# A change to a kernel

A Trainium2 kernel in raw Bass for eight cores. Each change is traced through the code before it is run; then its result is given, and at the end why.

## The inputs

From the reference program:

~~~python
kernel_name = 'mk_prb_d1_jaxref_1024_3d6b6d'
def setup_inputs(seed: int = 0):
    np.random.seed(seed)
    _w = jnp.asarray
    def _L0_attn_setup():
        import jax, jax.numpy as jnp
        import numpy as np
        D_K = 128
        key = jax.random.key(seed)
        ks = jax.random.split(key, 5)
        B, T, D = (4, 2048, 1024)
        scale = 0.02
        return {'x': jax.random.normal(ks[0], (B, T, D), dtype=jnp.float32), 'Wq': jax.random.normal(ks[1], (D, D_K), dtype=jnp.float32) * scale, 'Wk': jax.random.normal(ks[2], (D, D_K), dtype=jnp.float32) * scale, 'Wv': jax.random.normal(ks[3], (D, D_K), dtype=jnp.float32) * scale, 'Wo': jax.random.normal(ks[4], (D_K, D), dtype=jnp.float32) * scale}
    _L0_attn_in = _L0_attn_setup()
    def _L0_ffn_setup():
        import jax, jax.numpy as jnp
        import numpy as np
        B, S, D_MODEL, D_FF = (4, 2048, 1024, 4096)
        def _quantum_transform(hidden, theta, w_real, w_imag):
            imag = w_imag * jnp.sin(theta + hidden * 0.1)
            quantum_phase = jnp.cos(theta) * w_real + jnp.sin(theta) * w_imag
            return hidden + quantum_phase * imag * 0.1
        key = jax.random.key(seed)
        ks = jax.random.split(key, 8)
        return {'x': jax.random.normal(ks[0], (B, S, D_MODEL), dtype=jnp.float32), 'W1': jax.random.normal(ks[1], (D_MODEL, D_FF), dtype=jnp.float32) * (1.0 / np.sqrt(D_MODEL)), 'b1': jnp.zeros((D_FF,), dtype=jnp.float32), 'quantum_phases': jax.random.normal(ks[2], (D_FF,), dtype=jnp.float32) * (2.0 * np.pi), 'quantum_weights_real': jax.random.normal(ks[3], (D_FF,), dtype=jnp.float32) * 0.1, 'quantum_weights_imag': jax.random.normal(ks[4], (D_FF,), dtype=jnp.float32) * 0.1, 'W2': jax.random.normal(ks[5], (D_FF, D_MODEL), dtype=jnp.float32) * (1.0 / np.sqrt(D_FF)), 'b2': jnp.zeros((D_MODEL,), dtype=jnp.float32)}
    _L0_ffn_in = _L0_ffn_setup()
    _d = {
        "L0_attn_x": _L0_attn_in["x"],
        "L0_attn_Wq": _L0_attn_in["Wq"],
        "L0_attn_Wk": _L0_attn_in["Wk"],
        "L0_attn_Wv": _L0_attn_in["Wv"],
        "L0_attn_Wo": _L0_attn_in["Wo"],
        "L0_ffn_W1": _L0_ffn_in["W1"],
        "L0_ffn_b1": _L0_ffn_in["b1"],
        "L0_ffn_quantum_phases": _L0_ffn_in["quantum_phases"],
        "L0_ffn_quantum_weights_real": _L0_ffn_in["quantum_weights_real"],
        "L0_ffn_quantum_weights_imag": _L0_ffn_in["quantum_weights_imag"],
        "L0_ffn_W2": _L0_ffn_in["W2"],
        "L0_ffn_b2": _L0_ffn_in["b2"],
    }
    _x0 = _d["L0_attn_x"]
    _d["L0_attn_x"] = jax.random.normal(jax.random.fold_in(jax.random.key(seed), 1), (16, 2048, 1024), dtype=_x0.dtype)
    del _x0
    return _d
~~~

## The kernel

This version passes the check below.

~~~python
import math
import numpy as np
import ml_dtypes
from contextlib import ExitStack
import concourse.bass as bass
import concourse.mybir as mybir
from concourse.bass_utils import run_bass_kernel_spmd
F32 = mybir.dt.float32
BF16 = mybir.dt.bfloat16
AF = mybir.ActivationFunctionType
ALU = mybir.AluOpType
AX = mybir.AxisListType
NCORE = 8
T = 2048
D = 1024
DK = 128
DFF = 4096
NSEQ = 2
NTOK = NSEQ * T
NCD = D // 128
NCF = DFF // 128
GT = 256
NG = NTOK // GT
GPS = T // GT
QSCALE = float(DK) ** -0.5
LNEPS = 1e-5
LAG = 4
NRB = 6
PIECES = (2, 2, 2, 2, 4, 4, 4, 4, 4, 4)
NPIECE = len(PIECES)
FIRST = [sum(PIECES[:p]) for p in range(NPIECE)]
PIECE_OF = [p for p in range(NPIECE) for _ in range(PIECES[p])]
MAGIC = 1.5 * 2.0 ** 23
PI_HI = 3.140625
PI_LO = math.pi - PI_HI
class Queue:
    def __init__(self, sem):
        self.sem = sem
        self.count = 0
        self.items = []
        self.passed = {}
    def after(self, *tokens):
        for tok in tokens:
            if tok is None:
                continue
            sem, value = tok
            if self.passed.get(sem.name, 0) >= value:
                continue
            self.passed[sem.name] = value
            self.items.append(lambda e, sem=sem, value=value: e.wait_ge(sem, value))
    def do(self, fn):
        self.items.append(fn)
    def mark(self, fn):
        self.count += 1
        self.items.append(lambda e: fn(e).then_inc(self.sem, 1))
        return (self.sem, self.count)
    def run(self, engine):
        for fn in self.items:
            fn(engine)
class Landing:
    def __init__(self, sem):
        self.sem = sem
        self.n = 0
    def start(self, queue, fn):
        self.n += 16
        queue.do(lambda e: fn(e).then_inc(self.sem, 16))
        return (self.sem, self.n)
def build_nc():
    nc = bass.Bass("TRN2", target_bir_lowering=False)
    def dram(name, shape, dt=F32, kind="ExternalInput"):
        return nc.dram_tensor(name, shape, dt, kind=kind).ap()
    x_in = dram("x", [NTOK, D])
    w1 = dram("w1", [D * DFF])
    w2 = dram("w2", [DFF * D])
    wqkv = dram("wqkv", [128, 3 * NCD * DK])
    wo = dram("wo", [DK, D])
    fpar = dram("fpar", [128, 4 * NCF])
    b2rep = dram("b2rep", [128, D])
    maskd = dram("maskd", [128, 128], BF16)
    idn = dram("idn", [128, 128], BF16)
    fcst = dram("fcst", [128, 8])
    out = dram("out", [NTOK, D], kind="ExternalOutput")
    with ExitStack() as ctx:
        def sbuf(name, shape, dt=F32):
            return ctx.enter_context(nc.sbuf_tensor(name, shape, dt))
        def psum(name, shape, dt=F32):
            return ctx.enter_context(nc.psum_tensor(name, shape, dt))
        def sem(name):
            return ctx.enter_context(nc.semaphore(name))
        W1_sb = sbuf("W1_sb", [128, NCD * DFF], BF16)
        W2_sb = sbuf("W2_sb", [128, NCF * D], BF16)
        Wqkv_sb = sbuf("Wqkv_sb", [128, 3 * NCD * DK], BF16)
        Wq_sb, Wk_sb, Wv_sb = (Wqkv_sb[:, i * NCD * DK:(i + 1) * NCD * DK]
                               for i in range(3))
        Wo_sb = sbuf("Wo_sb", [128, D], BF16)
        b2_sb = sbuf("b2_sb", [128, D])
        fp_sb = sbuf("fp_sb", [128, 4 * NCF])
        Rp_sb = sbuf("Rp_sb", [128, NCF])
        ph_sb = sbuf("ph_sb", [128, NCF])
        idn_sb = sbuf("idn_sb", [128, 128], BF16)
        mask_sb = sbuf("mask_sb", [128, 128], BF16)
        fc_sb = sbuf("fc_sb", [128, 8])
        X = [sbuf(f"X{i}", [128, D]) for i in range(5)]
        xn_tm = sbuf("xn_tm", [128, D], BF16)
        xn = [sbuf(f"xn{i}", [128, NCD * GT], BF16) for i in range(3)]
        Q_fm = sbuf("Q_fm", [128, GT], BF16)
        K_fm = sbuf("K_fm", [128, T], BF16)
        V_tm = sbuf("V_tm", [128, T], BF16)
        lg = sbuf("lg", [128, T])
        pr = sbuf("pr", [128, T], BF16)
        pT = sbuf("pT", [128, T], BF16)
        diag = sbuf("diag", [128, 128], BF16)
        o_fm = [sbuf(f"o_fm{i}", [128, GT], BF16) for i in range(2)]
        rb = [sbuf(f"rb{i}", [128, GT], BF16) for i in range(NRB)]
        ss = [sbuf(f"ss{i}", [128, GT], BF16) for i in range(2)]
        u2 = [sbuf(f"u2{i}", [128, GT]) for i in range(2)]
        bn = [sbuf(f"bn{i}", [128, 12]) for i in range(2)]
        mv = [sbuf(f"mv{i}", [128, 2]) for i in range(2)]
        rs = [sbuf(f"rs{i}", [128, 2]) for i in range(2)]
        mx = sbuf("mx", [128, 8])
        sm = [sbuf(f"sm{i}", [128, 2]) for i in range(2)]
        psO = [psum(f"psO{i}", [128, 512]) for i in range(4)]
        psW = [psum(f"psW{i}", [128, 512]) for i in range(2)]
        psA = [psum(f"psA{i}", [128, 512]) for i in range(2)]
        pe = Queue(sem("s_pe"))
        dve = Queue(sem("s_dve"))
        act = Queue(sem("s_act"))
        pool = Queue(sem("s_pool"))
        sp = Queue(sem("s_sp"))
        land = lambda name: Landing(sem(name))
        l_const = land("l_const")
        l_idn = land("l_idn")
        l_mask = land("l_mask")
        l_b2 = land("l_b2")
        l_fc = land("l_fc")
        l_w1 = [land(f"l_w1_{i}") for i in range(NPIECE)]
        l_w2 = [land(f"l_w2_{i}") for i in range(NPIECE)]
        l_wqkv = land("l_wqkv")
        l_wo = land("l_wo")
        l_x = [land(f"l_x{i}") for i in range(5)]
        l_o = [[land(f"l_o{i}{h}") for h in range(2)] for i in range(5)]
        t_x = {}
        def load_x(tile, buf, *free):
            sp.after(*free)
            t_x[tile] = l_x[buf].start(sp, lambda e: e.dma_start(
                X[buf][:], x_in[tile * 128:(tile + 1) * 128, :]))
        load_x(0, 0)
        load_x(1, 1)
        load_x(2, 2)
        load_x(3, 3)
        t_const = l_const.start(act, lambda e: e.dma_start(fp_sb[:], fpar))
        t_fc = l_fc.start(act, lambda e: e.dma_start(fc_sb[:], fcst))
        t_idn = l_idn.start(act, lambda e: e.dma_start(idn_sb[:], idn))
        t_w1, t_w2 = {}, {}
        def load_w1(p):
            cols = NCD * PIECES[p] * 128
            src = w1[FIRST[p] * 128 * D:FIRST[p] * 128 * D + 128 * cols].rearrange(
                "(p c) -> p c", p=128)
            dst = W1_sb[:, FIRST[p] * D:FIRST[p] * D + cols]
            t_w1[p] = l_w1[p].start(pool, lambda e: e.dma_start(dst, src))
        def load_w2(p):
            cols = PIECES[p] * D
            src = w2[FIRST[p] * 128 * D:FIRST[p] * 128 * D + 128 * cols].rearrange(
                "(p c) -> p c", p=128)
            dst = W2_sb[:, FIRST[p] * D:FIRST[p] * D + cols]
            t_w2[p] = l_w2[p].start(pool, lambda e: e.dma_start(dst, src))
        def w1_block(c, k):
            p = PIECE_OF[c]
            at = FIRST[p] * D + (k * PIECES[p] + c - FIRST[p]) * 128
            return W1_sb[:, at:at + 128]
        load_w1(0)
        load_w2(0)
        load_w1(1)
        load_w2(1)
        b1c = fp_sb[:, 0:NCF]
        thc = fp_sb[:, NCF:2 * NCF]
        wrc = fp_sb[:, 2 * NCF:3 * NCF]
        wic = fp_sb[:, 3 * NCF:4 * NCF]
        tmp = [lg[:, i * NCF:(i + 1) * NCF] for i in range(6)]
        act.do(lambda e: e.preload_act_table_set("trig_and_small"))
        dve.after(t_const)
        k0 = dve.mark(lambda e: e.tensor_scalar(
            tmp[0], thc, 1.0 / math.pi, MAGIC, ALU.mult, ALU.add))
        dve.after(k0)
        k1 = dve.mark(lambda e: e.tensor_scalar(
            tmp[0], tmp[0], MAGIC, None, ALU.subtract))
        dve.after(k1)
        k2 = dve.mark(lambda e: e.scalar_tensor_tensor(
            tmp[1], tmp[0], -PI_HI, thc, ALU.mult, ALU.add))
        dve.after(k2)
        k3 = dve.mark(lambda e: e.scalar_tensor_tensor(
            tmp[1], tmp[0], -PI_LO, tmp[1], ALU.mult, ALU.add))
        act.after(k3, t_fc)
        act.do(lambda e: e.activation(tmp[2], tmp[1], AF.Sin))
        t_sc = act.mark(lambda e: e.activation(
            tmp[3], tmp[1], AF.Sin, bias=fc_sb[:, 0:1]))
        def phases():
            dve.after(t_sc)
            k4 = dve.mark(lambda e: e.tensor_tensor(tmp[4], tmp[3], wrc, ALU.mult))
            k5 = dve.mark(lambda e: e.tensor_tensor(tmp[5], tmp[2], wic, ALU.mult))
            dve.after(k5)
            k6 = dve.mark(lambda e: e.tensor_tensor(tmp[4], tmp[4], tmp[5], ALU.add))
            dve.after(k6)
            t_rp = dve.mark(lambda e: e.scalar_tensor_tensor(
                Rp_sb[:], tmp[4], 0.1, wic, ALU.mult, ALU.mult))
            t_ph = dve.mark(lambda e: e.scalar_tensor_tensor(
                ph_sb[:], b1c, 0.1, tmp[1], ALU.mult, ALU.add))
            return t_rp, t_ph
        bank_no = [0]
        bank_free = [None, None]
        def take_bank():
            b = bank_no[0] % 2
            bank_no[0] += 1
            return b, bank_free[b]
        t_xn = {}
        xn_buf = [g % 3 for g in range(NG)]
        t_tm_free = {}
        f1_done = {}
        ln_ix = [0]
        def ln_stats(tile, buf):
            i = ln_ix[0] % 2
            ln_ix[0] += 1
            dve.after(t_x[tile])
            dve.do(lambda e: e.bn_stats(bn[i][:, 0:6], X[buf][:, 0:512]))
            t = dve.mark(lambda e: e.bn_stats(bn[i][:, 6:12], X[buf][:, 512:1024]))
            dve.after(t)
            t = dve.mark(lambda e: e.bn_aggr(mv[i][:], bn[i][:]))
            pool.after(t)
            t = pool.mark(lambda e: e.tensor_scalar(
                rs[i][:, 0:1], mv[i][:, 1:2], LNEPS, None, ALU.add))
            pool.after(t, t_fc)
            t = pool.mark(lambda e: e.tensor_tensor(
                rs[i][:, 1:2], rs[i][:, 0:1], fc_sb[:, 1:2], ALU.pow))
            return i, t
        def ln_norm(buf, st, tm, tm_key):
            i, t = st
            dve.after(t, t_tm_free.get(tm_key))
            return dve.mark(lambda e: e.tensor_scalar(
                tm, X[buf][:], mv[i][:, 0:1], rs[i][:, 1:2],
                ALU.subtract, ALU.mult))
        def ln_transpose(tile, tm, tm_key, t_norm):
            g, tt = divmod(tile, 2)
            b, free = take_bank()
            ps = psA[b][:].bitcast(BF16)
            pe.after(t_norm, t_idn, free)
            for k in range(NCD):
                fn = lambda e, k=k: e.transpose(
                    ps[:, k * 128:(k + 1) * 128], tm[:, k * 128:(k + 1) * 128],
                    idn_sb[:])
                if k < NCD - 1:
                    pe.do(fn)
            t = pe.mark(fn)
            t_tm_free[tm_key] = t
            dve.after(t, f1_done[g - 3] if g >= 3 else None)
            dst = xn[xn_buf[g]][:].rearrange("p (k n) -> p k n", k=NCD)[
                :, :, tt * 128:(tt + 1) * 128]
            t_xn[g, tt] = bank_free[b] = dve.mark(lambda e: e.tensor_copy(
                dst, ps.rearrange("p (k n) -> p k n", k=NCD)))
        t_q, t_k, t_v = {}, {}, {}
        def qk(g):
            b, free = take_bank()
            xg = xn[xn_buf[g]]
            pe.after(t_xn[g, 0], t_xn[g, 1], t_wqkv, free)
            for col, w in ((0, Wq_sb), (GT, Wk_sb)):
                for k in range(NCD):
                    fn = lambda e, k=k, col=col, w=w: e.matmul(
                        psA[b][:, col:col + GT], w[:, k * DK:(k + 1) * DK],
                        xg[:, k * GT:(k + 1) * GT], start=(k == 0),
                        stop=(k == NCD - 1), skip_group_check=True)
                    if col == 0 or k < NCD - 1:
                        pe.do(fn)
            t = pe.mark(fn)
            pos = (g % GPS) * GT
            act.after(t)
            t_q[g] = act.mark(lambda e: e.activation(
                Q_fm[:], psA[b][:, 0:GT], AF.Copy, scale=QSCALE))
            t_k[g] = bank_free[b] = act.mark(lambda e: e.copy(
                K_fm[:, pos:pos + GT], psA[b][:, GT:2 * GT]))
        def vv(g):
            b, free = take_bank()
            xg = xn[xn_buf[g]]
            pe.after(t_wqkv, free)
            for tt in range(2):
                for k in range(NCD):
                    fn = lambda e, k=k, tt=tt: e.matmul(
                        psA[b][:, tt * 128:(tt + 1) * 128],
                        xg[:, k * GT + tt * 128:k * GT + (tt + 1) * 128],
                        Wv_sb[:, k * DK:(k + 1) * DK], start=(k == 0),
                        stop=(k == NCD - 1), skip_group_check=True)
                    if tt == 0 or k < NCD - 1:
                        pe.do(fn)
            t = pe.mark(fn)
            pos = (g % GPS) * GT
            act.after(t)
            t_v[g] = bank_free[b] = act.mark(lambda e: e.copy(
                V_tm[:, pos:pos + GT], psA[b][:, 0:GT]))
        state = {"exp": None, "pt": None}
        t_max, t_exp, t_diag, t_pt, t_o = {}, {}, {}, {}, {}
        wo_done = {}
        seg_w = lambda J, si: min((J % 16 + 1) * 128 - si * 512, 512)
        n_seg = lambda J: (J % 16) // 4 + 1
        def logits(J, si):
            g, half = divmod(J, 2)
            w = seg_w(J, si)
            last = si == n_seg(J) - 1
            b, free = take_bank()
            pe.after(t_q[g], t_k[g], t_mask, t_idn, free)
            fn = lambda e: e.matmul(
                psA[b][:, 0:w], Q_fm[:, half * 128:(half + 1) * 128],
                K_fm[:, si * 512:si * 512 + w], start=True, stop=not last,
                skip_group_check=True)
            if last:
                pe.do(fn)
                fn = lambda e: e.matmul(
                    psA[b][:, w - 128:w], idn_sb[:], mask_sb[:], start=False,
                    stop=True, skip_group_check=True)
            t = pe.mark(fn)
            dve.after(t, state["exp"])
            t = dve.mark(lambda e: e.tensor_scalar(
                lg[:, si * 512:si * 512 + w], psA[b][:, 0:w], 1.0, None,
                ALU.mult, ALU.max, accum_out=mx[:, si:si + 1]))
            bank_free[b] = t
            if last:
                dve.after(t)
                t_max[J] = dve.mark(lambda e: e.tensor_reduce(
                    mx[:, 4:5], mx[:, 0:si + 1], AX.X, ALU.max, negate=True))
        def expo(J):
            n = (J % 16 + 1) * 128
            act.do(lambda e: e.preload_act_table_set("exp_and_others"))
            act.after(t_max[J], state["pt"])
            state["exp"] = t_exp[J] = act.mark(lambda e: e.activation(
                pr[:, 0:n], lg[:, 0:n], AF.Exp, bias=mx[:, 4:5],
                accum_out=sm[J % 2][:, 0:1]))
            act.do(lambda e: e.preload_act_table_set("trig_and_small"))
            dve.after(t_exp[J])
            t = dve.mark(lambda e: e.reciprocal(sm[J % 2][:, 1:2], sm[J % 2][:, 0:1]))
            dve.after(t, state["pt"])
            t_diag[J] = dve.mark(lambda e: e.tensor_scalar(
                diag[:], idn_sb[:], sm[J % 2][:, 1:2], None, ALU.mult))
        def probs_t(J, si):
            w = seg_w(J, si)
            b, free = take_bank()
            pe.after(t_diag[J], free)
            for c in range(w // 128):
                fn = lambda e, c=c: e.matmul(
                    psA[b][:, c * 128:(c + 1) * 128],
                    pr[:, si * 512 + c * 128:si * 512 + (c + 1) * 128],
                    diag[:], start=True, stop=True, skip_group_check=True)
                if c < w // 128 - 1:
                    pe.do(fn)
            state["pt"] = t = pe.mark(fn)
            dve.after(t)
            t_pt[J, si] = bank_free[b] = dve.mark(lambda e: e.tensor_copy(
                pT[:, si * 512:si * 512 + w], psA[b][:, 0:w]))
        def weighted(J):
            g, half = divmod(J, 2)
            qi = J % 16
            b, free = take_bank()
            pe.after(t_pt[J, n_seg(J) - 1], t_v[g], free)
            for c in range(qi + 1):
                fn = lambda e, c=c: e.matmul(
                    psA[b][:, 0:128], V_tm[:, c * 128:(c + 1) * 128],
                    pT[:, c * 128:(c + 1) * 128], start=(c == 0),
                    stop=(c == qi), skip_group_check=True)
                if c < qi:
                    pe.do(fn)
            t = pe.mark(fn)
            act.after(t, wo_done[g - 2] if g >= 2 else None)
            t_o[J] = bank_free[b] = act.mark(lambda e: e.copy(
                o_fm[g % 2][:, half * 128:(half + 1) * 128], psA[b][:, 0:128]))
        passes = [(0, 0, 6, False), (1, 0, 10, False), (0, 6, 18, True),
                  (1, 10, 24, True), (0, 18, 32, False), (1, 24, 32, False)]
        passes += [(g, 0, NCF, True) for g in range(2, NG)]
        units = [(g, c, c == a, c == b - 1, b == NCF, c == b - 1 and attn)
                 for g, a, b, attn in passes for c in range(a, b)]
        NU = len(units)
        t_sin, t_stt, t_relu, t_f2 = {}, {}, {}, {}
        bank_out = [None] * 4
        res = {}
        t_res = {}
        def f1(u):
            g, c = units[u][:2]
            xg = xn[xn_buf[g]]
            pe.after(t_w1[PIECE_OF[c]], t_xn[g, 0], t_xn[g, 1], t_stt.get(u - 2))
            for k in range(NCD):
                fn = lambda e, k=k: e.matmul(
                    psW[u % 2][:, 0:GT],
                    w1_block(c, k),
                    xg[:, k * GT:(k + 1) * GT], start=(k == 0),
                    stop=(k == NCD - 1), skip_group_check=True)
                if k < NCD - 1:
                    pe.do(fn)
            t = pe.mark(fn)
            f1_done[g] = t
            act.after(t, t_ph, t_stt.get(u - 2))
            t_sin[u] = act.mark(lambda e: e.activation(
                ss[u % 2][:], psW[u % 2][:, 0:GT], AF.Sin, scale=0.1,
                bias=ph_sb[:, c:c + 1]))
            dve.after(t_sin[u], t_rp, t_relu.get(u - 2))
            t_stt[u] = dve.mark(lambda e: e.scalar_tensor_tensor(
                u2[u % 2][:], ss[u % 2][:], Rp_sb[:, c:c + 1],
                psW[u % 2][:, 0:GT], ALU.mult, ALU.add))
        def relu(u):
            c = units[u][1]
            act.after(t_stt[u], t_f2.get(u - NRB))
            t_relu[u] = act.mark(lambda e: e.activation(
                rb[u % NRB][:], u2[u % 2][:], AF.Relu, bias=b1c[:, c:c + 1]))
        def evict(g, i, done):
            tt, h = divmod(i, 2)
            xt = X[res[g][tt]]
            dve.after(done, t_res[g][tt])
            bank_out[i] = dve.mark(lambda e: e.tensor_tensor(
                xt[:, h * 512:(h + 1) * 512], psO[i][:],
                xt[:, h * 512:(h + 1) * 512], ALU.add))
            return bank_out[i]
        def store(g, i, t):
            tt, h = divmod(i, 2)
            buf = res[g][tt]
            tile = 2 * g + tt
            sp.after(t)
            return l_o[buf][h].start(sp, lambda e: e.dma_start(
                out[tile * 128:(tile + 1) * 128, h * 512:(h + 1) * 512],
                X[buf][:, h * 512:(h + 1) * 512]))
        later = {}
        x_free = []
        def f2(u, slot):
            g, c, first, last, final, attn = units[u]
            pe.after(t_relu[u], t_w2[PIECE_OF[c]])
            if attn:
                pe.after(t_wo, t_o[2 * g], t_o[2 * g + 1])
                for i in range(4):
                    tt, h = divmod(i, 2)
                    fn = lambda e, i=i, tt=tt, h=h: e.matmul(
                        psO[i][:], o_fm[g % 2][:, tt * 128:(tt + 1) * 128],
                        Wo_sb[:, h * 512:(h + 1) * 512], start=False,
                        stop=False, skip_group_check=True)
                    if i < 3:
                        pe.do(fn)
                wo_done[g] = pe.mark(fn)
            done = []
            for i in range(4):
                tt, h = divmod(i, 2)
                if first:
                    pe.after(bank_out[i])
                fn = lambda e, i=i, tt=tt, h=h: e.matmul(
                    psO[i][:], rb[u % NRB][:, tt * 128:(tt + 1) * 128],
                    W2_sb[:, c * D + h * 512:c * D + (h + 1) * 512],
                    start=first, stop=last, skip_group_check=True)
                if last or i == 3:
                    done.append(pe.mark(fn))
                else:
                    pe.do(fn)
            t_f2[u] = done[-1]
            if last:
                def finish(pair):
                    for i in pair:
                        t = evict(g, i, done[i])
                        if final:
                            t = store(g, i, t)
                            if i % 2 == 1:
                                buf = res[g][i // 2]
                                x_free.append((buf, (
                                    (l_o[buf][0].sem, l_o[buf][0].n), t)))
                finish((0, 1))
                later.setdefault(slot + 1, []).append(lambda: finish((2, 3)))
        plan = {}
        def at(slot, fn):
            plan.setdefault(slot, []).append(fn)
        ln_state = {}
        def take_x(tile):
            buf, free = x_free.pop(0)
            load_x(tile, buf, *free)
            return buf
        def plan_ln(g):
            base = 32 * (g - 2)
            a, b = 2 * g, 2 * g + 1
            def load(tile):
                ln_state[tile] = 4 if tile == 4 else take_x(tile)
            def stats(tile):
                ln_state[tile] = (ln_state[tile], ln_stats(tile, ln_state[tile]))
            def norm(tile):
                buf, st = ln_state[tile]
                t = ln_norm(buf, st, xn_tm[:], "tm")
                ln_state[tile] = t
                x_free.append((buf, (t,)))
            def trans(tile):
                ln_transpose(tile, xn_tm[:], "tm", ln_state[tile])
            if a != 4:
                at(base + 6, lambda: load(a))
            else:
                ln_state[a] = 4
            at(base + 12, lambda: stats(a))
            at(base + 14, lambda: norm(a))
            at(base + 15, lambda: load(b))
            at(base + 21, lambda: stats(b))
            at(base + 24, lambda: trans(a))
            at(base + 26, lambda: norm(b))
            at(base + 28, lambda: trans(b))
        def plan_tile(J, l0, e0, t0, p0):
            for si in range(n_seg(J)):
                at(l0 + si, lambda si=si: logits(J, si))
                at(t0 + si, lambda si=si: probs_t(J, si))
            at(e0, lambda: expo(J))
            at(p0, lambda: weighted(J))
        def plan_att(g):
            base = 32 * (g - 1)
            at(base + 4, lambda: qk(g))
            at(base + 4, lambda: vv(g))
            plan_tile(2 * g, base + 6, base + 10, base + 13, base + 18)
            plan_tile(2 * g + 1, base + 14, base + 19, base + 22, base + 27)
        def plan_res(g):
            base = 32 * g
            def load(tt):
                res.setdefault(g, []).append(take_x(2 * g + tt))
            def bias(tt):
                buf = res[g][tt]
                pool.after(t_x[2 * g + tt], t_b2)
                t = pool.mark(lambda e: e.tensor_tensor(
                    X[buf][:], X[buf][:], b2_sb[:], ALU.add))
                t_res.setdefault(g, []).append(t)
            for tt in range(2):
                at(base + 16 + 2 * tt, lambda tt=tt: load(tt))
                at(base + 22 + 2 * tt, lambda tt=tt: bias(tt))
        def residual_in_place(tile, t_norm):
            g, tt = divmod(tile, 2)
            res.setdefault(g, []).append(tile)
            pool.after(t_norm, t_b2)
            t = pool.mark(lambda e: e.tensor_tensor(
                X[tile][:], X[tile][:], b2_sb[:], ALU.add))
            t_res.setdefault(g, []).append(t)
        tms = [(xn_tm[:], "tm"), (pr[:, 0:D], "p0"), (pr[:, D:2 * D], "p1"),
               (lg[:, 1024:1536].bitcast(BF16), "lg")]
        sts, norms = {}, {}
        sts[0] = ln_stats(0, 0)
        t_rp, t_ph = phases()
        sts[1] = ln_stats(1, 1)
        load_w1(2)
        load_w2(2)
        def norm(tile):
            norms[tile] = ln_norm(tile, sts[tile], *tms[tile])
        norm(0)
        norm(1)
        ln_transpose(0, *tms[0], norms[0])
        ln_transpose(1, *tms[1], norms[1])
        sp.after(norms[1])
        load_x(4, 4)
        t_mask = l_mask.start(sp, lambda e: e.dma_start(mask_sb[:], maskd))
        t_b2 = l_b2.start(sp, lambda e: e.dma_start(b2_sb[:], b2rep))
        for tile in (2, 3):
            sts[tile] = ln_stats(tile, tile)
        load_w1(3)
        load_w2(3)
        t_wqkv = l_wqkv.start(pool, lambda e: e.dma_start(Wqkv_sb[:], wqkv))
        load_w1(4)
        load_w2(4)
        t_wo = l_wo.start(pool, lambda e: e.dma_start(Wo_sb[:], wo))
        for p in range(5, NPIECE):
            load_w1(p)
            load_w2(p)
        at(0, lambda: norm(2))
        at(1, lambda: norm(3))
        at(2, lambda: ln_transpose(2, *tms[2], norms[2]))
        at(4, lambda: ln_transpose(3, *tms[3], norms[3]))
        def first_attention():
            state["exp"] = t_rp
            dve.after(t_tm_free["lg"], t_ph)
            state["pt"] = t_tm_free["p1"]
            act.after(t_tm_free["p0"])
        for tile in range(4):
            at(6 + tile, lambda tile=tile: residual_in_place(tile, norms[tile]))
        at(18, lambda: qk(0))
        at(19, lambda: vv(0))
        at(20, first_attention)
        plan_tile(0, 20, 21, 23, 24)
        plan_tile(1, 22, 25, 27, 28)
        at(27, lambda: qk(1))
        at(28, lambda: vv(1))
        plan_tile(2, 29, 30, 32, 33)
        plan_tile(3, 31, 34, 36, 37)
        for g in range(2, NG):
            plan_ln(g)
            plan_att(g)
            plan_res(g)
        for slot in range(NU + LAG + 1):
            if slot < NU:
                f1(slot)
                if slot >= 1:
                    relu(slot - 1)
            elif slot == NU:
                relu(NU - 1)
            for fn in later.pop(slot, []):
                fn()
            for fn in plan.pop(slot, []):
                fn()
            if 0 <= slot - LAG < NU:
                f2(slot - LAG, slot)
        for buf in range(5):
            for h in range(2):
                if l_o[buf][h].n:
                    sp.after((l_o[buf][h].sem, l_o[buf][h].n))
        with nc.Block() as block:
            @block.sync
            def _(e):
                sp.run(e)
            @block.gpsimd
            def _(e):
                pool.run(e)
            @block.vector
            def _(e):
                dve.run(e)
            @block.scalar
            def _(e):
                act.run(e)
            @block.tensor
            def _(e):
                pe.run(e)
    return nc
def kernel(L0_attn_x, L0_attn_Wq, L0_attn_Wk, L0_attn_Wv, L0_attn_Wo,
           L0_ffn_W1, L0_ffn_b1, L0_ffn_quantum_phases,
           L0_ffn_quantum_weights_real, L0_ffn_quantum_weights_imag,
           L0_ffn_W2, L0_ffn_b2):
    f32 = lambda a: np.ascontiguousarray(np.asarray(a, dtype=np.float32))
    x = f32(L0_attn_x)
    wq, wk, wv, wo = f32(L0_attn_Wq), f32(L0_attn_Wk), f32(L0_attn_Wv), f32(L0_attn_Wo)
    w1, w2 = f32(L0_ffn_W1), f32(L0_ffn_W2)
    b2 = f32(L0_ffn_b2)
    def by_piece(w, axes):
        return np.concatenate([np.ascontiguousarray(
            w(slice(128 * FIRST[p], 128 * (FIRST[p] + PIECES[p]))).transpose(axes)
        ).reshape(-1) for p in range(NPIECE)])
    w1r = by_piece(lambda f: w1[:, f].reshape(NCD, 128, -1), (1, 0, 2))
    w2r = by_piece(lambda f: w2[f].reshape(-1, 128, D), (1, 0, 2))
    rows = lambda w: w.reshape(NCD, 128, DK).transpose(1, 0, 2).reshape(128, NCD * DK)
    wqkv = np.ascontiguousarray(np.concatenate([rows(wq), rows(wk), rows(wv)], axis=1))
    per_feat = lambda a: f32(a).reshape(NCF, 128).T
    fpar = np.ascontiguousarray(np.concatenate(
        [per_feat(L0_ffn_b1), per_feat(L0_ffn_quantum_phases),
         per_feat(L0_ffn_quantum_weights_real),
         per_feat(L0_ffn_quantum_weights_imag)], axis=1))
    b2rep = np.ascontiguousarray(np.broadcast_to(b2.reshape(1, D), (128, D)))
    maskd = np.where(np.triu(np.ones((128, 128), dtype=bool), k=1),
                     np.float32(-1e9), np.float32(0.0)).astype(ml_dtypes.bfloat16)
    idn = np.eye(128, dtype=ml_dtypes.bfloat16)
    fcst = np.zeros((128, 8), dtype=np.float32)
    fcst[:, 0] = math.pi / 2
    fcst[:, 1] = -0.5
    nc = build_nc()
    in_maps = []
    for i in range(NCORE):
        xc = np.ascontiguousarray(x[NSEQ * i:NSEQ * (i + 1)].reshape(NTOK, D))
        in_maps.append({
            "x": xc, "w1": w1r, "w2": w2r, "wqkv": wqkv, "wo": wo,
            "fpar": fpar, "b2rep": b2rep, "maskd": maskd, "idn": idn, "fcst": fcst,
        })
    res = run_bass_kernel_spmd(nc, in_maps, core_ids=list(range(NCORE)))
    outs = [r["out"].reshape(NSEQ, T, D) for r in res.results]
    return np.ascontiguousarray(np.concatenate(outs, axis=0))
~~~

## The check

Each version is built for the chip and then run in the instruction-level simulator with its race detector on. The run must end, and the outputs must be finite and agree with the reference within bounds. A version can fail by a data race, a semaphore race, a deadlock, NaN or inf, wrong values, a read of memory that it has not written, or a refusal by the build. The simulator fills memory that was never written with NaN and refuses most reads of bytes that still belong to an earlier tile.

## Change 1, to the kernel above

~~~diff
--- before.py
+++ after.py
@@ -24,8 +24,8 @@
 GPS = T // GT
 QSCALE = float(DK) ** -0.5
 LNEPS = 1e-5
-LAG = 4
-NRB = 6
+LAG = 5
+NRB = 12
 PIECES = (2, 2, 2, 2, 4, 4, 4, 4, 4, 4)
 NPIECE = len(PIECES)
 FIRST = [sum(PIECES[:p]) for p in range(NPIECE)]
@@ -93,7 +93,6 @@
         Wq_sb, Wk_sb, Wv_sb = (Wqkv_sb[:, i * NCD * DK:(i + 1) * NCD * DK]
                                for i in range(3))
         Wo_sb = sbuf("Wo_sb", [128, D], BF16)
-        b2_sb = sbuf("b2_sb", [128, D])
         fp_sb = sbuf("fp_sb", [128, 4 * NCF])
         Rp_sb = sbuf("Rp_sb", [128, NCF])
         ph_sb = sbuf("ph_sb", [128, NCF])
@@ -131,7 +130,7 @@
         l_const = land("l_const")
         l_idn = land("l_idn")
         l_mask = land("l_mask")
-        l_b2 = land("l_b2")
+        l_b2 = [land(f"l_b2_{i}") for i in range(5)]
         l_fc = land("l_fc")
         l_w1 = [land(f"l_w1_{i}") for i in range(NPIECE)]
         l_w2 = [land(f"l_w2_{i}") for i in range(NPIECE)]
@@ -349,8 +348,8 @@
                 if c < w // 128 - 1:
                     pe.do(fn)
             state["pt"] = t = pe.mark(fn)
-            dve.after(t)
-            t_pt[J, si] = bank_free[b] = dve.mark(lambda e: e.tensor_copy(
+            act.after(t)
+            t_pt[J, si] = bank_free[b] = act.mark(lambda e: e.copy(
                 pT[:, si * 512:si * 512 + w], psA[b][:, 0:w]))
         def weighted(J):
             g, half = divmod(J, 2)
@@ -368,11 +367,11 @@
             act.after(t, wo_done[g - 2] if g >= 2 else None)
             t_o[J] = bank_free[b] = act.mark(lambda e: e.copy(
                 o_fm[g % 2][:, half * 128:(half + 1) * 128], psA[b][:, 0:128]))
-        passes = [(0, 0, 6, False), (1, 0, 10, False), (0, 6, 18, True),
-                  (1, 10, 24, True), (0, 18, 32, False), (1, 24, 32, False)]
-        passes += [(g, 0, NCF, True) for g in range(2, NG)]
-        units = [(g, c, c == a, c == b - 1, b == NCF, c == b - 1 and attn)
-                 for g, a, b, attn in passes for c in range(a, b)]
+        passes = [(0, 0, 6), (1, 0, 10), (0, 6, 18), (1, 10, 24), (0, 18, 32),
+                  (1, 24, 32)]
+        passes += [(g, 0, NCF) for g in range(2, NG)]
+        units = [(g, c, c == a, c == b - 1, b == NCF)
+                 for g, a, b in passes for c in range(a, b)]
         NU = len(units)
         t_sin, t_stt, t_relu, t_f2 = {}, {}, {}, {}
         bank_out = [None] * 4
@@ -396,20 +395,23 @@
             t_sin[u] = act.mark(lambda e: e.activation(
                 ss[u % 2][:], psW[u % 2][:, 0:GT], AF.Sin, scale=0.1,
                 bias=ph_sb[:, c:c + 1]))
-            dve.after(t_sin[u], t_rp, t_relu.get(u - 2))
+            if u >= 1:
+                relu(u - 1)
+            dve.after(t_sin[u], t_rp)
             t_stt[u] = dve.mark(lambda e: e.scalar_tensor_tensor(
                 u2[u % 2][:], ss[u % 2][:], Rp_sb[:, c:c + 1],
                 psW[u % 2][:, 0:GT], ALU.mult, ALU.add))
         def relu(u):
             c = units[u][1]
-            act.after(t_stt[u], t_f2.get(u - NRB))
-            t_relu[u] = act.mark(lambda e: e.activation(
-                rb[u % NRB][:], u2[u % 2][:], AF.Relu, bias=b1c[:, c:c + 1]))
-        def evict(g, i, done):
+            dve.after(t_stt[u], t_f2.get(u - NRB))
+            t_relu[u] = dve.mark(lambda e: e.tensor_scalar(
+                rb[u % NRB][:], u2[u % 2][:], b1c[:, c:c + 1], 0.0,
+                ALU.add, ALU.max))
+        def evict(g, i, done, final):
             tt, h = divmod(i, 2)
             xt = X[res[g][tt]]
-            dve.after(done, t_res[g][tt])
-            bank_out[i] = dve.mark(lambda e: e.tensor_tensor(
+            dve.after(done, t_res[g][tt] if final else None)
+            partial[g, i] = bank_out[i] = dve.mark(lambda e: e.tensor_tensor(
                 xt[:, h * 512:(h + 1) * 512], psO[i][:],
                 xt[:, h * 512:(h + 1) * 512], ALU.add))
             return bank_out[i]
@@ -421,48 +423,49 @@
             return l_o[buf][h].start(sp, lambda e: e.dma_start(
                 out[tile * 128:(tile + 1) * 128, h * 512:(h + 1) * 512],
                 X[buf][:, h * 512:(h + 1) * 512]))
-        later = {}
         x_free = []
-        def f2(u, slot):
-            g, c, first, last, final, attn = units[u]
-            pe.after(t_relu[u], t_w2[PIECE_OF[c]])
-            if attn:
-                pe.after(t_wo, t_o[2 * g], t_o[2 * g + 1])
-                for i in range(4):
-                    tt, h = divmod(i, 2)
-                    fn = lambda e, i=i, tt=tt, h=h: e.matmul(
-                        psO[i][:], o_fm[g % 2][:, tt * 128:(tt + 1) * 128],
-                        Wo_sb[:, h * 512:(h + 1) * 512], start=False,
-                        stop=False, skip_group_check=True)
-                    if i < 3:
-                        pe.do(fn)
-                wo_done[g] = pe.mark(fn)
-            done = []
+        partial = {}
+        def wo_share(g):
+            pe.after(t_wo, t_o[2 * g], t_o[2 * g + 1])
+            for i in range(4):
+                tt, h = divmod(i, 2)
+                fn = lambda e, i=i, tt=tt, h=h: e.matmul(
+                    psO[i][:], o_fm[g % 2][:, tt * 128:(tt + 1) * 128],
+                    Wo_sb[:, h * 512:(h + 1) * 512], start=False,
+                    stop=False, skip_group_check=True)
+                if i < 3:
+                    pe.do(fn)
+            wo_done[g] = pe.mark(fn)
+        def f2(us):
+            g = units[us[0]][0]
+            first, last, final = units[us[0]][2], units[us[-1]][3], units[us[-1]][4]
+            for u in us:
+                pe.after(t_relu[u], t_w2[PIECE_OF[units[u][1]]])
             for i in range(4):
                 tt, h = divmod(i, 2)
                 if first:
                     pe.after(bank_out[i])
-                fn = lambda e, i=i, tt=tt, h=h: e.matmul(
-                    psO[i][:], rb[u % NRB][:, tt * 128:(tt + 1) * 128],
-                    W2_sb[:, c * D + h * 512:c * D + (h + 1) * 512],
-                    start=first, stop=last, skip_group_check=True)
-                if last or i == 3:
-                    done.append(pe.mark(fn))
-                else:
-                    pe.do(fn)
-            t_f2[u] = done[-1]
-            if last:
-                def finish(pair):
-                    for i in pair:
-                        t = evict(g, i, done[i])
-                        if final:
-                            t = store(g, i, t)
-                            if i % 2 == 1:
-                                buf = res[g][i // 2]
-                                x_free.append((buf, (
-                                    (l_o[buf][0].sem, l_o[buf][0].n), t)))
-                finish((0, 1))
-                later.setdefault(slot + 1, []).append(lambda: finish((2, 3)))
+                for u in us:
+                    c = units[u][1]
+                    fn = lambda e, i=i, tt=tt, h=h, u=u, c=c: e.matmul(
+                        psO[i][:], rb[u % NRB][:, tt * 128:(tt + 1) * 128],
+                        W2_sb[:, c * D + h * 512:c * D + (h + 1) * 512],
+                        start=first and u == us[0], stop=last and u == us[-1],
+                        skip_group_check=True)
+                    if u == us[-1] and (last or i == 3):
+                        done = pe.mark(fn)
+                    else:
+                        pe.do(fn)
+                if last:
+                    t = evict(g, i, done, final)
+                    if final:
+                        t = store(g, i, t)
+                        if h == 1:
+                            buf = res[g][tt]
+                            x_free.append((buf, (
+                                (l_o[buf][0].sem, l_o[buf][0].n), t)))
+            for u in us:
+                t_f2[u] = done
         plan = {}
         def at(slot, fn):
             plan.setdefault(slot, []).append(fn)
@@ -490,43 +493,41 @@
             else:
                 ln_state[a] = 4
             at(base + 12, lambda: stats(a))
-            at(base + 14, lambda: norm(a))
+            at(base + 13, lambda: norm(a))
             at(base + 15, lambda: load(b))
-            at(base + 21, lambda: stats(b))
-            at(base + 24, lambda: trans(a))
-            at(base + 26, lambda: norm(b))
-            at(base + 28, lambda: trans(b))
+            wait = 6 if g == 3 else 0
+            at(base + 18 + wait, lambda: trans(a))
+            at(base + 20, lambda: stats(b))
+            at(base + 23 + wait // 2, lambda: norm(b))
+            at(base + 26 + wait // 3, lambda: trans(b))
+        lag = {}
         def plan_tile(J, l0, e0, t0, p0):
             for si in range(n_seg(J)):
                 at(l0 + si, lambda si=si: logits(J, si))
-                at(t0 + si, lambda si=si: probs_t(J, si))
+                at(t0 + 2 * (si // 2), lambda si=si: probs_t(J, si))
             at(e0, lambda: expo(J))
             at(p0, lambda: weighted(J))
+            lag[e0 + 2] = lag[e0 + 3] = 3
+            lag[e0 + 4] = lag[e0 + 5] = 4
         def plan_att(g):
             base = 32 * (g - 1)
-            at(base + 4, lambda: qk(g))
+            at(base + 3, lambda: qk(g))
             at(base + 4, lambda: vv(g))
-            plan_tile(2 * g, base + 6, base + 10, base + 13, base + 18)
-            plan_tile(2 * g + 1, base + 14, base + 19, base + 22, base + 27)
+            plan_tile(2 * g, base + 5, base + 10, base + 14, base + 18)
+            plan_tile(2 * g + 1, base + 17, base + 22, base + 26, base + 30)
         def plan_res(g):
             base = 32 * g
             def load(tt):
                 res.setdefault(g, []).append(take_x(2 * g + tt))
-            def bias(tt):
-                buf = res[g][tt]
-                pool.after(t_x[2 * g + tt], t_b2)
-                t = pool.mark(lambda e: e.tensor_tensor(
-                    X[buf][:], X[buf][:], b2_sb[:], ALU.add))
-                t_res.setdefault(g, []).append(t)
             for tt in range(2):
                 at(base + 16 + 2 * tt, lambda tt=tt: load(tt))
-                at(base + 22 + 2 * tt, lambda tt=tt: bias(tt))
-        def residual_in_place(tile, t_norm):
-            g, tt = divmod(tile, 2)
-            res.setdefault(g, []).append(tile)
-            pool.after(t_norm, t_b2)
-            t = pool.mark(lambda e: e.tensor_tensor(
-                X[tile][:], X[tile][:], b2_sb[:], ALU.add))
+                at(base + 19 + 2 * tt, lambda tt=tt: add_b2(g, tt, t_x[2 * g + tt]))
+            at(base + 14, lambda: wo_share(g))
+        def add_b2(g, tt, *ready):
+            buf = res[g][tt]
+            pool.after(*ready)
+            t = l_b2[buf].start(pool, lambda e: e.dma_start(
+                X[buf][:], b2rep, accum_op=ALU.add))
             t_res.setdefault(g, []).append(t)
         tms = [(xn_tm[:], "tm"), (pr[:, 0:D], "p0"), (pr[:, D:2 * D], "p1"),
                (lg[:, 1024:1536].bitcast(BF16), "lg")]
@@ -545,7 +546,6 @@
         sp.after(norms[1])
         load_x(4, 4)
         t_mask = l_mask.start(sp, lambda e: e.dma_start(mask_sb[:], maskd))
-        t_b2 = l_b2.start(sp, lambda e: e.dma_start(b2_sb[:], b2rep))
         for tile in (2, 3):
             sts[tile] = ln_stats(tile, tile)
         load_w1(3)
@@ -566,8 +566,12 @@
             dve.after(t_tm_free["lg"], t_ph)
             state["pt"] = t_tm_free["p1"]
             act.after(t_tm_free["p0"])
-        for tile in range(4):
-            at(6 + tile, lambda tile=tile: residual_in_place(tile, norms[tile]))
+        res[0], res[1] = [0, 1], [2, 3]
+        for tt in range(2):
+            at(40, lambda tt=tt: add_b2(0, tt, partial[0, 2 * tt], partial[0, 2 * tt + 1]))
+            at(50, lambda tt=tt: add_b2(1, tt, partial[1, 2 * tt], partial[1, 2 * tt + 1]))
+        at(30, lambda: wo_share(0))
+        at(41, lambda: wo_share(1))
         at(18, lambda: qk(0))
         at(19, lambda: vv(0))
         at(20, first_attention)
@@ -581,19 +585,27 @@
             plan_ln(g)
             plan_att(g)
             plan_res(g)
-        for slot in range(NU + LAG + 1):
+        pass_end = [u for u in range(NU) if units[u][3]]
+        end_of = [min(e for e in pass_end if e >= u) for u in range(NU)]
+        nxt = 0
+        for slot in range(NU + 4):
             if slot < NU:
                 f1(slot)
-                if slot >= 1:
-                    relu(slot - 1)
             elif slot == NU:
                 relu(NU - 1)
-            for fn in later.pop(slot, []):
-                fn()
             for fn in plan.pop(slot, []):
                 fn()
-            if 0 <= slot - LAG < NU:
-                f2(slot - LAG, slot)
+            while nxt < NU and slot - nxt >= lag.get(slot, LAG):
+                end = end_of[nxt]
+                if nxt < end - 2:
+                    f2([nxt])
+                    nxt += 1
+                elif slot >= end + 3:
+                    f2(list(range(nxt, end + 1)))
+                    nxt = end + 1
+                else:
+                    break
+        assert nxt == NU and not plan
         for buf in range(5):
             for h in range(2):
                 if l_o[buf][h].n:
~~~

### Trace

1. The diff, hunk by hunk.
 - LAG goes 4→5 and NRB 6→12 (`rb` tiles). `b2_sb` is removed, and `l_b2` becomes five landings.
 - `probs_t` evacuates psA to `pT` on ScalarE instead of VectorE.
 - `passes`/`units` lose the `attn` field.
 - `f1` now calls `relu(u - 1)` before the STT and drops `t_relu.get(u - 2)`. `relu` becomes a VectorE `tensor_scalar` with add, max.
 - `evict` waits on `t_res` only when final, and records `partial`.
 - `wo_share` is split out of `f2`. `f2` takes a list of units and evicts each psO bank at once; `later` is gone.
 - `plan_ln`, `plan_tile` and `plan_att` get new slots and a `lag` table.
 - The b2 addition becomes an accumulating Pool DMA into X (`add_b2`), at slots 40/50 for groups 0/1.
 - The main loop issues f2 by `nxt`.

2. Space: `rb` grows by 6·256·2 = 3072 bytes per partition and `b2_sb` frees 4096. The total falls. Four semaphores are added, and the total stays below the 256 on the core, of which some are reserved.

3. Same-engine hazard on `u2`: may `stt(u)` overwrite `u2[u%2]` while `relu(u-2)` reads it? The VectorE order is relu(u-2), stt(u-1), relu(u-1), stt(u). relu(u-1) is preceded by `dve.after(t_stt[u])` for its own unit, which is a wait on stt(u-1). That count is above relu(u-2)'s count, so relu(u-2) has completed. The same wait orders relu's read of `u2` after its write, which the Trainium skill's VectorE page says needs a semaphore. `ss` and `psW` keep `t_stt.get(u - 2)` on ScalarE and TensorE.

4. `rb` reuse: relu(v) writes rb[v%12] and waits `t_f2.get(v-12)`. Could that still be None when v≥12? relu(v) is recorded at slot v+1. Unit v-12 is issued at the latest five slots after its number, at slot v-7, so the token exists. The token is the mark at i==3 of the last unit in the list, after every read of every unit in it.

5. The new relu operands: fp32 SBUF input, fp32 [128,1] `b1c`, immediate 0.0, bf16 SBUF output. All are legal, and (u2+b1) max 0 is the same value as before. `b1c` is loaded under `t_const`, which VectorE waited on at the start.

6. f2 scheduling, startup. The passes end at units 5, 15, 27, 41, 55, 63.
 - Units 3–5 go at slot 8, and 13–15 at slot 18.
 - Unit 16 goes at slot 21. Slots 23/24 have lag 3 and bring nxt to 22.
 - Slots 27/28 have lag 3: slot 27 sends 22–24 if still pending, then nxt=25 breaks until slot 30.
 - At lag 3, f2(u) at u+3 finds t_relu[u], recorded at u+1.
 - Last: end=511 goes at slot 514, inside range(516), so the assertion on nxt holds. The latest plan key is 480+21=501, so plan is empty.

7. Does `wo_share` fall inside an open accumulation, since it uses start=False?
 - wo_share(0) at slot 30 runs in plan, before f2([25,26,27]) in that slot and after f2([16]) at 21. Its t_o[0], t_o[1] come from slots 24 and 28.
 - wo_share(1) at 41: unit 28 was sent at slot 32 (lag 3), and the pass closes at 44. weighted(2), weighted(3) were at 33, 37.
 - wo_share(g) at 32g+14: the first unit is at 32g+5, the end at 32g+34, and t_o[2g+1] at 32g-2.
 
 So each lands once, in its own group's banks, with the bits set by the `start` matmul as the Trainium skill's PSUM page describes. `o_fm[g%2]` is rewritten at 32(g-1)+18 after wo_done[g-2], already recorded (slot 30 against 50 for g=2).

8. psO eviction: each bank's last matmul is marked and `evict` waits on it. The next pass waits `bank_out[i]` before its start matmul. TensorE writing bank i+1 while VectorE reads bank i concerns different banks, so no collision.

9. X for groups 0 and 1: the partial evictions at slot 8/30 and 18/44 add psO to raw X. Is X read after the previous partial write? The later pass's matmuls waited `bank_out`, and the evict waits on those matmuls, so the order is transitive. LN reads of X precede on VectorE, with many waits between.
 - add_b2(0) at 40 waits partial[0,·] from slot 30. The next evict of group 0 is final, at 58, and waits t_res[0].
 - add_b2(1) at 50 waits the partials of slot 44. The final is at 66.
 
 No access runs beside the accumulating DMA.

10. Groups ≥2: add_b2 at base+19/21 waits t_x of loads recorded at base+16/18, and the only evict is final and waits t_res. Pool issues it, which the Trainium skill's DMA page requires for accumulation. fp32 to fp32 needs no cast. Could two DMAs share l_b2[buf] in flight? A second use follows a new load, which follows the stores, which follow the evict that waited on the first. One is outstanding at most.

11. The `x_free` supply. Slot 13 appends 4, 15 takes it, 23 appends, 38 takes, 45 appends, 47 takes, 58 appends 4 and then 0,1, and 66 appends 2,3. Group 2's phase: 70 takes 4, 77 returns it, 79 takes 0, 80 takes 1, 82 takes 2, 87 returns 0, 98 returns 1,2. That leaves five again before slot 102. Never empty at a take.

12. LN moves. For g=3, trans(6) is at 56, trans(7) at 60 and norm(7) at 58. xn[0] is last read by unit 55, recorded at slot 55, so `f1_done[0]` is final at 56. Without the shift it would be stale; with it, the write is ordered. For g=4, trans is at 82 and the last unit of group 1 is 63. norm(7) at 58 follows trans(6) at 56, so the `tm` token is right. qk(3) at 67 follows 60, and qk(2) at 35 follows 26.

13. Attention buffers.
 - Q_fm: qk(2) at 35 follows logits(3) at 31. In steady state qk at base+3 follows the previous logits, up to base-32+20.
 - V_tm for the new sequence: vv(8) at 228 follows weighted(15) at 222.
 - lg: logits at base+17 wait exp of base+10.
 - pr and diag: expo at base+22 waits the last `pt`, recorded by base+16.
 - pT: ScalarE's write waits the probs_t mark on TensorE, which comes after the previous weighted matmuls, and those complete in program order.
 - psA: `bank_free` now carries a ScalarE token, and the next user of that bank waits on it. Two probs_t in one slot use alternate banks.
 - weighted waits the last segment's ScalarE mark; ScalarE is strict FIFO, so earlier segments are covered.

14. Deadlock: every wait uses a token already recorded by an earlier builder call, and every queue keeps recording order, so no cycle can form. Values: b2 is added once per tile, before the final store.

15. Weighing: no fault was found. The riskiest new access is the accumulating DMA into X between partial evictions, closed by `add_b2(0, tt, partial[0, 2 * tt], partial[0, 2 * tt + 1])` on one side and `t_res[g][tt] if final` on the other. The forecast is a pass.

Verdict before the run: it passes the check (chance of passing: 88 in 100).

### Result

The version passed the check. It also gave the right result on a Trainium2 chip.

## Why change 1 passed

A near version failed with a data race:

~~~text
RaceCondition: Single-core race (core 0)
WRITE(xn0) without proper synchronization with prior op READ(xn0) which is PE instruction #809, but this WRITE is only synchronized with PE instructions through #792.
Prior Instruction I-6283 :  PE Matmult out=[dt.float32@psW0_set:[[512, 128], [1, 256]]] in=[dt.bfloat16@xn0_set:[[2048, 128], [1, 256]], dt.bfloat16@W1_sb_set+28672:[[32768, 128], [1, 128]]] start_tensor_calc=True stop_tensor_calc=False tile_size=(128, 128) tile_position=(0, 0) 
Current Instruction I-876 : DVE TensorCopy out=[dt.bfloat16@xn0_set:[[2048, 128], [256, 8], [1, 128]]] in=[dt.bfloat16@psA1_set:[[1024, 128], [1, 1024]]]  update:S[s_dve]++1
~~~

From that version to this one:

~~~diff
--- before.py
+++ after.py
@@ -496,8 +496,9 @@
             at(base + 13, lambda: norm(a))
             at(base + 15, lambda: load(b))
-            at(base + 18, lambda: trans(a))
+            wait = 6 if g == 3 else 0
+            at(base + 18 + wait, lambda: trans(a))
             at(base + 20, lambda: stats(b))
-            at(base + 23, lambda: norm(b))
-            at(base + 26, lambda: trans(b))
+            at(base + 23 + wait // 2, lambda: norm(b))
+            at(base + 26 + wait // 3, lambda: trans(b))
         lag = {}
         def plan_tile(J, l0, e0, t0, p0):
~~~

The easiest place to break was the reuse of `xn[0]`. `xn_buf` gives groups 0 and 3 the same buffer. The copy into it waits on `f1_done[g - 3]`, and that entry is whatever `f1` stored last when the copy is recorded.

Group 0 reads `xn[0]` in units 0–5, 16–27 and 42–55, so the token is complete only from slot 55. The near version recorded `trans(6)` at 32+18 = slot 50, with the token of unit 50.

The message fits. The prior read uses `W1_sb` at 28672, which is c = 28, k = 0. Its even bank `psW0` agrees with unit 42+10 = 52. The write is the tile-6 half of `xn0`, synchronised only through PE #792, short of #809.

`wait = 6 if g == 3 else 0` moves that call to slot 56. `norm(7)` moves from 55 to 58, so it still follows `trans(6)`, the reader of the single `xn_tm`. `trans(7)` moves from 58 to 60, still before `qk(3)` at 67. The kernel before the change had `trans(a)` at base+24, also slot 56.

The rule comes from the code and the message: a wait covers only work recorded before its token was taken.

The added accumulating DMA is held by the `partial` tokens, `t_x` and `t_res`. The Trainium skill's DMA page asks for the waits on the DMAs, `t_x` and `t_res`.

The trace in hindsight. The forecast was right. Step 12 decided it: last reader unit 55, copy at slot 56, and a stale token without the shift, which is what the near version's run showed. Step 6 is false in one place: "slot 27 sends 22–24 if still pending". Unit 22 goes at slot 26, where the lag is 4, and slot 27 sends 23 and 24; the order of the group is unchanged. The pass agrees with the closings on `u2` in step 3, on `wo_share` in step 7 and on the accumulating DMA in steps 9 and 10. No step rested on left-out lines.

To carry over. When a change moves a builder call that looks up a "last reader" token such as `f1_done[g - 3]`, compare its new slot with the slot of the buffer's last reader, and check that the calls sharing its staging buffer keep their order.
